# A change to a kernel

A Trainium2 kernel in Tile for eight cores. Each change is traced through the code before it is run; then its result is given, and at the end why.

## The inputs

From the reference program:

~~~python
kernel_name = 'mk_adj_resnorm_d1_adj_r2_d3861d'
~~~

The reference program's inputs, by name, type and shape, before any split over the cores:

~~~text
x: bfloat16 [32, 256, 128]
adj: bfloat16 [32, 256, 256]
L0_gnn_w_se: bfloat16 [3, 128]
L0_gnn_b_se: bfloat16 [3]
L0_gnn_conv1_w: bfloat16 [128, 128, 1]
L0_gnn_bn1_g: bfloat16 [128]
L0_gnn_bn1_b: bfloat16 [128]
L0_gnn_bn1_m: bfloat16 [128]
L0_gnn_bn1_v: bfloat16 [128]
L0_gnn_conv2_w: bfloat16 [128, 128, 17]
L0_gnn_bn2_g: bfloat16 [128]
L0_gnn_bn2_b: bfloat16 [128]
L0_gnn_bn2_m: bfloat16 [128]
L0_gnn_bn2_v: bfloat16 [128]
L0_gnn_w_msg: bfloat16 [128, 128]
L0_gnn_b_msg: bfloat16 [128]
L0_gnn_w_ih: bfloat16 [384, 256]
L0_gnn_b_ih: bfloat16 [384]
L0_gnn_w_hh: bfloat16 [384, 128]
L0_gnn_b_hh: bfloat16 [384]
~~~

## The kernel

This version passes the check below.

~~~python
import concourse.bass as bass
import concourse.tile as tile
from concourse import mybir
from concourse.libnrt import PhysicalAddress, get_dma_mask_from_physical, logical_to_physical_core_id
from concourse.masks import make_identity
ACT = mybir.ActivationFunctionType
ALU = mybir.AluOpType
AX = mybir.AxisListType
BF = mybir.dt.bfloat16
F32 = mybir.dt.float32
I32 = mybir.dt.int32
NB, N, D, TAPS = 4, 256, 128, 17
T = NB * N
EPS = 1e-5
def input_shard_spec():
    eight = ("core_a", "core_b", "hbm")
    return {"x": (eight, None, None), "adj": (eight, None, None)}
def kernel(tc, ins, outs):
    nc = tc.nc
    I = {k.replace("L0_gnn_", ""): v for k, v in ins.items()}
    out = outs[0]
    ET = mybir.EngineType
    with (
        tc.sbuf_pool(name="sb", bufs=1) as P,
        tc.tile_pool(name="ps", bufs=1, space=bass.MemoryType.PSUM) as PS,
        nc.allow_non_contiguous_dma("bias columns"),
    ):
        y = P.tile([128, NB, 2, D], BF, name="y")
        gather = [P.tile([128, 8, 2 * D], BF, name=f"gather{b}") for b in range(NB)]
        with tc.manual_schedule(engines={ET.PE, ET.Activation, ET.DVE, ET.Pool, ET.SP}):
            compute(tc, nc, I, P, PS, y, gather, out)
def compute(tc, nc, I, P, PS, y, gather, out):
    V = nc.vector
    col = lambda a: a.rearrange("(g p) -> p g", p=128)
    xT = P.tile([128, T], BF, name="xT")
    nc.sync.dma_start_transpose(xT[:], I["x"].rearrange("b n d -> (b n) d"))
    cb = P.tile([128, 16], BF, name="cb")
    wse3 = P.tile([128, 3], BF, name="wse3")
    nc.scalar.dma_start(out=wse3[:], in_=I["w_se"].rearrange("c d -> d c"))
    w2 = P.tile([128, D, TAPS], BF, name="w2")
    for i in range(2):
        nc.scalar.dma_start(out=w2[:, 64 * i : 64 * i + 64, :], in_=I["conv2_w"][:, 64 * i : 64 * i + 64, :])
    ri = P.tile([128, 1], I32, name="ri")
    nc.gpsimd.iota(ri[:], [[0, 1]], base=0, channel_multiplier=1)
    nc.gpsimd.dma_start(out=cb[:, 0:1], in_=col(I["bn1_v"]))
    nc.gpsimd.dma_start(out=cb[:, 2:3], in_=col(I["bn1_g"]))
    nc.gpsimd.dma_start(out=cb[:, 4:5], in_=col(I["bn1_m"]))
    ident = P.tile([128, 128], BF, name="ident")
    make_identity(nc, ident[:])
    nc.gpsimd.dma_start(out=cb[:, 1:2], in_=col(I["bn2_v"]))
    w1T = P.tile([128, D], BF, name="w1T")
    nc.sync.dma_start_transpose(w1T[:], I["conv1_w"].rearrange("o i k -> o (i k)"))
    nc.sync.dma_start(out=cb[:, 6:7], in_=col(I["bn1_b"]))
    nc.sync.dma_start(out=cb[:, 3:4], in_=col(I["bn2_g"]))
    bmsg = P.tile([128, D], BF, name="bmsg")
    nc.sync.dma_start(out=bmsg[:], in_=I["b_msg"].rearrange("(r d) -> r d", r=1).broadcast_to([128, D]))
    warm = P.tile([128, 512], BF, name="warm")
    V.memset(warm[:], -1.0)
    mhalf = P.tile([128, 2], F32, name="mhalf")
    nc.gpsimd.memset(mhalf[:], -0.5)
    leps = P.tile([128, 1], F32, name="leps")
    nc.gpsimd.memset(leps[:], (EPS / D) ** 0.5)
    wa = P.tile([1, 1], F32, name="wa")
    nc.scalar.activation(wa[:], warm[0:1, 0:1], ACT.Exp)
    wp = PS.tile([128, 512], F32, name="wp", tag="c", bufs=2)
    def spin(n, cols=512):
        for _ in range(n):
            nc.tensor.matmul(wp[:, 0:cols], warm[:, 0:128], warm[:, 0:cols], start=True, stop=True)
    spin(6)
    rm = P.tile([128, 1], I32, name="rm")
    V.tensor_single_scalar(rm[:], ri[:], 31, op=ALU.bitwise_and)
    rf = P.tile([128, 1], F32, name="rf")
    V.tensor_copy(rf[:], rm[:])
    K = P.tile([128, 16], F32, name="K")
    kc = lambda i: K[:, i : i + 1]
    isS, g2, g5, g8, g11, neg, loN, cN, t1, cM, oneM, isS2 = [kc(i) for i in range(12)]
    V.tensor_single_scalar(isS, rf[:], 2.5, op=ALU.is_lt)
    V.tensor_single_scalar(g2, rf[:], 2.5, op=ALU.is_gt)
    V.tensor_single_scalar(g5, rf[:], 5.5, op=ALU.is_gt)
    V.tensor_single_scalar(g8, rf[:], 8.5, op=ALU.is_gt)
    V.tensor_single_scalar(g11, rf[:], 11.5, op=ALU.is_gt)
    V.tensor_scalar(neg, isS, 1.0, None, op0=ALU.subtract)
    V.tensor_sub(loN, g5, g8)
    V.tensor_sub(oneM, g2, g8)
    V.tensor_scalar(isS2, isS, 2.0, None, op0=ALU.mult)
    V.scalar_tensor_tensor(t1, g5, -1.0, loN, op0=ALU.mult, op1=ALU.subtract)
    V.tensor_scalar(cN, t1, 1.0, None, op0=ALU.add)
    V.scalar_tensor_tensor(t1, g11, -2.0, g8, op0=ALU.mult, op1=ALU.add)
    V.tensor_add(cM, t1, isS2)
    b1 = P.tile([128, 1], F32, name="b1")
    wS = P.tile([128, 11, 3], BF, name="wS")
    V.tensor_copy(wS[:], wse3[:].unsqueeze(1).broadcast_to([128, 11, 3]))
    wSf = wS[:].rearrange("p a c -> p (a c)")
    sp = PS.tile([128, N], F32, name="sp", tag="g", bufs=4)
    for b in range(NB):
        nc.tensor.matmul(sp[32 * b : 32 * b + 32, :], wSf[:, 0:32], xT[:, b * N : (b + 1) * N], start=True, stop=True)
    spin(2)
    wmT = P.tile([128, D], BF, name="wmT")
    nc.sync.dma_start_transpose(wmT[:], I["w_msg"][:, :])
    whT = P.tile([128, 3 * D], BF, name="whT")
    nc.sync.dma_start_transpose(whT[:], I["w_hh"][:, :])
    adjT = P.tile([128, 2, NB * N], BF, name="adjT")
    nc.sync.dma_start_transpose(adjT[:], I["adj"].rearrange("b n m -> (b n) m"))
    wiT = P.tile([128, 2, 3 * D], BF, name="wiT")
    nc.sync.dma_start_transpose(wiT[:], I["w_ih"][:, :])
    ve = P.tile([128, 2], F32, name="ve")
    rs = P.tile([128, 2], F32, name="rs")
    sc = P.tile([128, 2], F32, name="sc")
    bb = P.tile([128, 2], F32, name="bb")
    def bn_scale(i):
        k = slice(i, i + 1)
        nc.gpsimd.tensor_scalar(ve[:, k], cb[:, k], EPS, None, op0=ALU.add)
        nc.gpsimd.tensor_tensor(rs[:, k], ve[:, k], mhalf[:, k], op=ALU.pow)
        nc.gpsimd.tensor_mul(sc[:, k], cb[:, 2 + i : 3 + i], rs[:, k])
    bn_scale(0)
    cen = P.tile([128, 128], BF, name="cen")
    V.tensor_scalar(cen[:], ident[:], -1.0 / D, None, op0=ALU.add)
    cen2 = P.tile([128, 128], BF, name="cen2")
    V.tensor_scalar(cen2[:], cen[:], 2.0, None, op0=ALU.mult)
    cenm = P.tile([128, 128], BF, name="cenm")
    V.tensor_scalar(cenm[:], cen[:], -1.0, None, op0=ALU.mult)
    h = P.tile([128, NB, 2, N // 2], BF, name="h")
    hp = []
    for i in range(2):
        p = PS.tile([128, 512], F32, name="p1", tag="g", bufs=4)
        nc.tensor.matmul(p[:], w1T[:], xT[:, i * 512 : (i + 1) * 512], start=True, stop=True)
        hp.append(p)
    def conv1_out(i):
        nc.scalar.activation(h[:, 2 * i : 2 * i + 2].rearrange("p b c j -> p b j c"), hp[i][:].rearrange("p (b j c) -> p b j c", b=2, c=2), ACT.Relu, bias=b1[:], scale=sc[:, 0:1])
    sb = P.tile([128, N], BF, name="sbf")
    V.tensor_copy(sb[:], sp[:])
    u = P.tile([128, N], BF, name="u")
    V.tensor_scalar(u[:], sb[:], neg, isS, op0=ALU.mult, op1=ALU.add)
    pq = P.tile([128, N], F32, name="pq")
    V.tensor_mul(pq[:], u[:], sb[:])
    fh = P.tile([128, N], BF, name="fh")
    V.tensor_copy(fh[:], pq[:])
    tn = P.tile([128, N], F32, name="tn")
    tm = P.tile([128, N], F32, name="tm")
    nc.gpsimd.tensor_mul(b1[:], cb[:, 4:5], sc[:, 0:1])
    nc.gpsimd.tensor_sub(b1[:], cb[:, 6:7], b1[:])
    V.tensor_scalar(tn[:], pq[:], loN, g8, op0=ALU.mult, op1=ALU.add)
    nc.gpsimd.tensor_scalar(tm[:], pq[:], g11, oneM, op0=ALU.mult, op1=ALU.add)
    nc.gpsimd.dma_start(out=cb[:, 5:6], in_=col(I["bn2_m"]))
    nc.gpsimd.dma_start(out=cb[:, 7:8], in_=col(I["bn2_b"]))
    bn_scale(1)
    nc.gpsimd.dma_start(out=cb[:, 8:11], in_=col(I["b_ih"]))
    nc.gpsimd.dma_start(out=cb[:, 11:14], in_=col(I["b_hh"]))
    nc.gpsimd.tensor_mul(bb[:, 1:2], cb[:, 5:6], sc[:, 1:2])
    nc.gpsimd.tensor_sub(bb[:, 1:2], cb[:, 7:8], bb[:, 1:2])
    gb = P.tile([128, 4], F32, name="gb")
    def gate_bias():
        nc.gpsimd.tensor_add(gb[:, 0:2], cb[:, 8:10], cb[:, 11:13])
        nc.gpsimd.tensor_scalar(gb[:, 1:2], gb[:, 1:2], -1.0, None, op0=ALU.mult)
        nc.gpsimd.tensor_copy(gb[:, 2:3], cb[:, 10:11])
        nc.gpsimd.tensor_copy(gb[:, 3:4], cb[:, 13:14])
    fn = P.tile([128, N], BF, name="fn")
    fm = P.tile([128, N], BF, name="fm")
    conv1_out(0)
    w2T = P.tile([128, TAPS, D], BF, name="w2T")
    wP = P.tile([128, 9, D], BF, name="wP")
    wQ = P.tile([128, 9, D], BF, name="wQ")
    hs = P.tile([128, NB, N // 2], BF, name="hs")
    taps = list(range(0, TAPS, 2)) + list(range(1, TAPS, 2))
    for g, (k0, kn) in enumerate(((0, 5), (5, 4), (9, 4), (13, 4))):
        p = PS.tile([128, 5, D], BF, name="pw", **(dict(tag="t", bufs=2) if g < 2 else dict(tag="g", bufs=4)))
        for k in range(k0, k0 + kn):
            nc.tensor.transpose(p[:, k - k0, :], w2[:, :, taps[k]], ident[:])
        if g < 2:
            V.tensor_copy(w2T[:, k0 : k0 + kn, :], p[:, 0:kn, :])
            if g == 0:
                V.tensor_add(hs[:, 0:2], h[:, 0:2, 0, :], h[:, 0:2, 1, :])
        else:
            nc.scalar.copy(w2T[:, k0 : k0 + kn, :], p[:, 0:kn, :])
    conv1_out(1)
    V.tensor_sub(wP[:, 0:4, :], w2T[:, 9:13, :], w2T[:, 0:4, :])
    V.scalar_tensor_tensor(fn[:], fh[:], cN, tn[:], op0=ALU.mult, op1=ALU.add)
    V.tensor_sub(wP[:, 4:8, :], w2T[:, 13:17, :], w2T[:, 4:8, :])
    V.tensor_scalar(wP[:, 8, :], w2T[:, 8, :], -1.0, None, op0=ALU.mult)
    V.scalar_tensor_tensor(fm[:], fh[:], cM, tm[:], op0=ALU.mult, op1=ALU.add)
    V.tensor_sub(wQ[:, 1:9, :], w2T[:, 9:17, :], w2T[:, 1:9, :])
    V.tensor_scalar(wQ[:, 0, :], w2T[:, 0, :], -1.0, None, op0=ALU.mult)
    V.tensor_add(hs[:, 2:4], h[:, 2:4, 0, :], h[:, 2:4, 1, :])
    xc = P.tile([128, T], BF, name="xc")
    conv_p = {}
    H = N // 2
    def conv2(b0, nb, part):
        bs = slice(b0, b0 + nb)
        if part == "T":
            conv_p[b0] = (PS.tile([128, nb, H], F32, name="pT", tag="c", bufs=2), PS.tile([128, 2, nb, H], F32, name="pPQ", tag="c", bufs=2))
        pT, pPQ = conv_p[b0]
        if part == "T":
            dst, w, src = pT[:], w2T, hs[:, bs, :]
        else:
            c = "PQ".index(part)
            dst, w, src = pPQ[:, c], (wP, wQ)[c], h[:, bs, 1 - c, :]
        for m in range(-4, 5):
            lo, hi = max(0, -m), min(H, H - m)
            nc.tensor.matmul(dst[:, :, lo:hi], w[:, m + 4, :], src[:, :, lo + m : hi + m], start=(part != "Q" and m == -4), stop=(m == 4), skip_group_check=True)
    tx = {}
    def conv_t(b0, nb):
        t = P.tile([128, nb, H], F32, name="tsb", bufs=2)
        nc.scalar.activation(t[:], conv_p[b0][0][:], ACT.Identity, bias=bb[:, 1:2], scale=sc[:, 1:2])
        tx[b0] = P.tile([128, 2, nb, H], F32, name="tx", bufs=2)
        xv = xT[:, b0 * N : (b0 + nb) * N].rearrange("p (b j c) -> p c b j", b=nb, c=2)
        nc.gpsimd.tensor_add(tx[b0][:], xv, t[:].unsqueeze(1).broadcast_to([128, 2, nb, H]))
    def conv_out(b0, nb):
        a = P.tile([128, 2, nb, H], F32, name="ca", bufs=2)
        V.scalar_tensor_tensor(a[:], conv_p[b0][1][:], sc[:, 1:2], tx[b0][:], op0=ALU.mult, op1=ALU.add)
        nc.scalar.activation(
            xc[:, b0 * N : (b0 + nb) * N].rearrange("p (b j c) -> p c b j", b=nb, c=2), a[:], ACT.Relu
        )
    msg = P.tile([128, 8, D], BF, name="msg")
    def messages():
        for i in range(2):
            p = PS.tile([128, 4, D], F32, name="pm", tag="g", bufs=4)
            nc.tensor.matmul(p[:], ident[:], bmsg[:].unsqueeze(1).broadcast_to([128, 4, D]), start=True, stop=False, skip_group_check=True)
            for c in range(4):
                k = 4 * i + c
                nc.tensor.matmul(p[:, c, :], xT[:, k * 128 : (k + 1) * 128], wmT[:], start=False, stop=True, skip_group_check=True)
            if i == 0:
                nc.scalar.activation(msg[:, 0:4, :], p[:], ACT.Relu)
            else:
                V.tensor_relu(msg[:, 4:8, :], p[:])
    xn = P.tile([128, T], BF, name="xn")
    am = P.tile([128, NB, 2, N], BF, name="am")
    def dist():
        ps = []
        for b in range(NB):
            p = PS.tile([128, 2, N], F32, name="pd", tag="g", bufs=4)
            ps.append(p)
        for mc in range(2):
            for b in range(NB):
                nc.tensor.matmul(
                    ps[b][:, mc, :],
                    fm[32 * b : 32 * b + 15, mc * 128 : (mc + 1) * 128],
                    fn[32 * b : 32 * b + 15, :],
                    start=True, stop=True,
                )
        for b in range(NB):
            e = P.tile([128, 2, N], BF, name="e", bufs=4)
            nc.scalar.activation(e[:], ps[b][:], ACT.Exp)
            V.tensor_mul(am[:, b], e[:], adjT[:, :, b * N : (b + 1) * N])
    def nmp(h):
        q = PS.tile([128, 2, N], F32, name="pn", tag="t", bufs=2)
        for i in range(2):
            b = 2 * h + i
            for mc in range(2):
                nc.tensor.matmul(q[:, i, :], msg[:, 2 * b + mc, :], am[:, b, mc, :], start=(i == 0 and mc == 0), stop=(mc == 1), skip_group_check=True)
        (nc.scalar.copy, V.tensor_copy)[h](xn[:, h * 512 : (h + 1) * 512], q[:].rearrange("p a n -> p (a n)"))
    G = lambda g: slice(g * D, (g + 1) * D)
    def mm(p, w, r, start, stop):
        nc.tensor.matmul(p, w, r, start=start, stop=stop, skip_group_check=True)
    class Piece:
        def __init__(self, b, c=None):
            self.b, self.c = b, c
            self.n = N if c is None else N // 2
            self.ts = slice(b * N, (b + 1) * N) if c is None else slice(b * N + c, (b + 1) * N, 2)
    def gru_pre(o):
        o.A = PS.tile([128, 2, o.n], F32, name="pA", tag="g", bufs=4)
        o.B = PS.tile([128, 2, o.n], F32, name="pB", tag="g", bufs=4)
        r, hn, gn, z = o.A[:, 0, :], o.A[:, 1, :], o.B[:, 0, :], o.B[:, 1, :]
        mm(r, whT[:, G(0)], xT[:, o.ts], True, False)
        mm(hn, whT[:, G(2)], xT[:, o.ts], False, True)
        mm(z, whT[:, G(1)], xT[:, o.ts], True, False)
        mm(r, wiT[:, 1, G(0)], xn[:, o.ts], False, False)
        mm(gn, wiT[:, 1, G(2)], xn[:, o.ts], False, False)
        mm(z, wiT[:, 1, G(1)], xn[:, o.ts], False, False)
    def gru_post(*os):
        for o in os:
            mm(o.A[:, 0, :], wiT[:, 0, G(0)], xc[:, o.ts], False, True)
        for o in os:
            mm(o.B[:, 1, :], wiT[:, 0, G(1)], xc[:, o.ts], False, True)
            mm(o.B[:, 0, :], wiT[:, 0, G(2)], xc[:, o.ts], False, True)
    def gate(*os):
        for o in os:
            o.r = P.tile([128, o.n], BF, name="r", bufs=2)
            nc.scalar.activation(o.r[:], o.A[:, 0, :], ACT.Sigmoid, bias=gb[:, 0:1])
        for o in os:
            o.z = P.tile([128, o.n], BF, name="omz", bufs=2)
            nc.scalar.activation(o.z[:], o.B[:, 1, :], ACT.Sigmoid, bias=gb[:, 1:2], scale=-1.0)
        for o in os:
            o.v = P.tile([128, o.n], F32, name="v", bufs=2)
            V.scalar_tensor_tensor(o.v[:], o.A[:, 1, :], gb[:, 3:4], o.r[:], op0=ALU.add, op1=ALU.mult)
        for o in os:
            V.tensor_add(o.v[:], o.B[:, 0, :], o.v[:])
    def cand(o):
        o.m = P.tile([128, o.n], BF, name="n", bufs=2)
        nc.scalar.activation(o.m[:], o.v[:], ACT.Tanh, bias=gb[:, 2:3])
    def early(o):
        o.w = P.tile([128, o.n], BF, name="w", bufs=2)
        V.tensor_mul(o.w[:], o.z[:], xT[:, o.ts])
    def late(o):
        o.t = P.tile([128, o.n], BF, name="tt", bufs=2)
        V.tensor_mul(o.t[:], o.z[:], o.m[:])
    def blend(o):
        d = P.tile([128, o.n], BF, name="d", bufs=2)
        V.tensor_sub(d[:], o.m[:], xT[:, o.ts])
        o.t = P.tile([128, o.n], BF, name="tt", bufs=2)
        V.tensor_mul(o.t[:], o.z[:], d[:])
    def ln_x(o):
        o.cs = range(2) if o.c is None else [o.c]
        o.q = PS.tile([128, len(o.cs), D], F32, name="py", tag="c" if o.b == 3 else "t", bufs=2)
        for i, c in enumerate(o.cs):
            nc.tensor.matmul(o.q[:, i, :], xT[:, o.b * N + c : (o.b + 1) * N : 2], cen2[:], start=(i == 0), stop=False, skip_group_check=True)
    def ln_w(o):
        nk = len(o.cs)
        for i in range(nk):
            nc.tensor.matmul(o.q[:, i, :], o.w[:, i::nk], cenm[:], start=False, stop=False, skip_group_check=True)
    def ln_t(o):
        nk = len(o.cs)
        for i in range(nk):
            nc.tensor.matmul(o.q[:, i, :], o.t[:, i::nk], cen[:], start=False, stop=True, skip_group_check=True)
    def ln_stat(o):
        nk = len(o.cs)
        ss = P.tile([128, nk], F32, name="ss", bufs=2)
        for i in range(nk):
            j = P.tile([128, D], BF, name="junk", bufs=2)
            nc.scalar.activation(j[:], o.q[:, i, :], ACT.Square, bias=leps[:], scale=D**-0.5, accum_out=ss[:, i : i + 1])
        o.g = P.tile([128, nk], F32, name="gl", bufs=2)
        nc.gpsimd.tensor_tensor(o.g[:], ss[:], mhalf[:, 0:nk], op=ALU.pow)
    def ln_out(o):
        if o.c is None:
            V.tensor_mul(y[:, o.b], o.q[:], o.g[:].unsqueeze(2).broadcast_to([128, 2, D]))
        else:
            V.tensor_scalar(y[:, o.b, o.c, :], o.q[:, 0, :], o.g[:], None, op0=ALU.mult)
    conv2(0, 2, "T")
    conv2(0, 2, "P")
    dist()
    conv_t(0, 2)
    gate_bias()
    messages()
    nc.scalar.activation(wa[:], warm[0:1, 0:1], ACT.Sigmoid)
    conv2(0, 2, "Q")
    nmp(0)
    conv_out(0, 2)
    nmp(1)
    with tc.collective(replica_groups=[list(range(8))], shared_outs=[g[:] for g in gather], sems=NB) as cc:
        out_v = out.rearrange("(r b) (p c) d -> b p r (c d)", r=8, c=2)
        def send(b, parts, sem):
            y_v = y[:, b].rearrange("p c d -> p (c d)")
            for arm in tc.SwitchCoreId([mybir.EngineType.Pool, mybir.EngineType.SP]):
                rank = arm.logical % 8
                phys = lambda r: logical_to_physical_core_id(arm.logical - rank + r, arm.node_id_4, trn_type="TRN2")
                masks = [get_dma_mask_from_physical(phys(r), phys(0)) for r in range(1, 8)]
                if rank:
                    root = PhysicalAddress.from_phys(phys(0), node_id=arm.node_id_4)
                    for i in range(parts):
                        cols = slice(i * 2 * D // parts, (i + 1) * 2 * D // parts)
                        cc.remote_dma(gather[b][:, rank, cols], y_v[:, cols], remote_sem=cc.sems[sem + i], pid=root.pnc, routing_id=root.rid, dma_engine_mask=masks[rank - 1])
                else:
                    if b == 0:
                        cc.wait_entry_barrier(synchronizes=[g[:] for g in gather])
                    inc = sum(bin(m).count("1") for m in masks)
                    nc.sync.dma_start(out=out_v[b, :, 0], in_=y_v)
                    for i in range(parts):
                        cc.wait_inc(cc.sems[sem + i], inc, acquire=[gather[b][:]])
                    nc.sync.dma_start(out=out_v[b, :, 1:8], in_=gather[b][:, 1:8, :])
        o0, o1, o2, o3 = (Piece(b) for b in range(NB))
        gru_pre(o0)
        gru_pre(o1)
        gru_post(o0, o1)
        gate(o0, o1)
        ln_x(o0)
        ln_x(o1)
        conv2(2, 1, "T")
        conv_t(2, 1)
        conv2(2, 1, "P")
        conv2(2, 1, "Q")
        cand(o0)
        cand(o1)
        blend(o0)
        conv_out(2, 1)
        blend(o1)
        gru_pre(o2)
        ln_t(o0)
        conv2(3, 1, "T")
        ln_stat(o0)
        gru_post(o2)
        gate(o2)
        conv_t(3, 1)
        ln_t(o1)
        ln_stat(o1)
        conv2(3, 1, "P")
        conv2(3, 1, "Q")
        ln_out(o0)
        send(0, 1, 0)
        cand(o2)
        conv_out(3, 1)
        blend(o2)
        ln_out(o1)
        send(1, 1, 1)
        gru_pre(o3)
        ln_x(o2)
        ln_x(o3)
        gru_post(o3)
        ln_t(o2)
        gate(o3)
        ln_stat(o2)
        early(o3)
        ln_w(o3)
        cand(o3)
        late(o3)
        ln_out(o2)
        send(2, 1, 2)
        ln_t(o3)
        ln_stat(o3)
        ln_out(o3)
        send(3, 1, 3)
~~~

## The check

Each version is built for the chip and then run in the instruction-level simulator with its race detector on. The run must end, and the outputs must be finite and agree with the reference within bounds. A version can fail by a data race, a semaphore race, a deadlock, NaN or inf, wrong values, a read of memory that it has not written, or a refusal by the build. The simulator fills memory that was never written with NaN and refuses most reads of bytes that still belong to an earlier tile. Tile gives a tile its slot at its first write; tiles of one tag take their slots in the order in which the code first writes them, while other ready work may be reordered; a deadlock over slots is found when the kernel is built.

## Change 1, to the kernel above

~~~diff
--- before.py
+++ after.py
@@ -32,11 +32,12 @@
 def compute(tc, nc, I, P, PS, y, gather, out):
     V = nc.vector
     col = lambda a: a.rearrange("(g p) -> p g", p=128)
+    cb = P.tile([128, 16], BF, name="cb")
     xT = P.tile([128, T], BF, name="xT")
     nc.sync.dma_start_transpose(xT[:], I["x"].rearrange("b n d -> (b n) d"))
-    cb = P.tile([128, 16], BF, name="cb")
     wse3 = P.tile([128, 3], BF, name="wse3")
     nc.scalar.dma_start(out=wse3[:], in_=I["w_se"].rearrange("c d -> d c"))
+    nc.scalar.dma_start(out=cb[:, 6:7], in_=col(I["bn1_b"]))
     w2 = P.tile([128, D, TAPS], BF, name="w2")
     for i in range(2):
         nc.scalar.dma_start(out=w2[:, 64 * i : 64 * i + 64, :], in_=I["conv2_w"][:, 64 * i : 64 * i + 64, :])
@@ -50,10 +51,17 @@
     nc.gpsimd.dma_start(out=cb[:, 1:2], in_=col(I["bn2_v"]))
     w1T = P.tile([128, D], BF, name="w1T")
     nc.sync.dma_start_transpose(w1T[:], I["conv1_w"].rearrange("o i k -> o (i k)"))
-    nc.sync.dma_start(out=cb[:, 6:7], in_=col(I["bn1_b"]))
     nc.sync.dma_start(out=cb[:, 3:4], in_=col(I["bn2_g"]))
     bmsg = P.tile([128, D], BF, name="bmsg")
     nc.sync.dma_start(out=bmsg[:], in_=I["b_msg"].rearrange("(r d) -> r d", r=1).broadcast_to([128, D]))
+    wmT = P.tile([128, D], BF, name="wmT")
+    nc.sync.dma_start_transpose(wmT[:], I["w_msg"][:, :])
+    adjT = P.tile([128, 2, NB * N], BF, name="adjT")
+    nc.sync.dma_start_transpose(adjT[:], I["adj"].rearrange("b n m -> (b n) m"))
+    whT = P.tile([128, 3 * D], BF, name="whT")
+    nc.sync.dma_start_transpose(whT[:], I["w_hh"][:, :])
+    wiT = P.tile([128, 2, 3 * D], BF, name="wiT")
+    nc.sync.dma_start_transpose(wiT[:], I["w_ih"][:, :])
     warm = P.tile([128, 512], BF, name="warm")
     V.memset(warm[:], -1.0)
     mhalf = P.tile([128, 2], F32, name="mhalf")
@@ -94,15 +102,6 @@
     sp = PS.tile([128, N], F32, name="sp", tag="g", bufs=4)
     for b in range(NB):
         nc.tensor.matmul(sp[32 * b : 32 * b + 32, :], wSf[:, 0:32], xT[:, b * N : (b + 1) * N], start=True, stop=True)
-    spin(2)
-    wmT = P.tile([128, D], BF, name="wmT")
-    nc.sync.dma_start_transpose(wmT[:], I["w_msg"][:, :])
-    whT = P.tile([128, 3 * D], BF, name="whT")
-    nc.sync.dma_start_transpose(whT[:], I["w_hh"][:, :])
-    adjT = P.tile([128, 2, NB * N], BF, name="adjT")
-    nc.sync.dma_start_transpose(adjT[:], I["adj"].rearrange("b n m -> (b n) m"))
-    wiT = P.tile([128, 2, 3 * D], BF, name="wiT")
-    nc.sync.dma_start_transpose(wiT[:], I["w_ih"][:, :])
     ve = P.tile([128, 2], F32, name="ve")
     rs = P.tile([128, 2], F32, name="rs")
     sc = P.tile([128, 2], F32, name="sc")
@@ -113,6 +112,10 @@
         nc.gpsimd.tensor_tensor(rs[:, k], ve[:, k], mhalf[:, k], op=ALU.pow)
         nc.gpsimd.tensor_mul(sc[:, k], cb[:, 2 + i : 3 + i], rs[:, k])
     bn_scale(0)
+    nc.gpsimd.tensor_mul(b1[:], cb[:, 4:5], sc[:, 0:1])
+    nc.gpsimd.tensor_sub(b1[:], cb[:, 6:7], b1[:])
+    nc.gpsimd.dma_start(out=cb[:, 5:6], in_=col(I["bn2_m"]))
+    nc.gpsimd.dma_start(out=cb[:, 7:8], in_=col(I["bn2_b"]))
     cen = P.tile([128, 128], BF, name="cen")
     V.tensor_scalar(cen[:], ident[:], -1.0 / D, None, op0=ALU.add)
     cen2 = P.tile([128, 128], BF, name="cen2")
@@ -127,6 +130,7 @@
         hp.append(p)
     def conv1_out(i):
         nc.scalar.activation(h[:, 2 * i : 2 * i + 2].rearrange("p b c j -> p b j c"), hp[i][:].rearrange("p (b j c) -> p b j c", b=2, c=2), ACT.Relu, bias=b1[:], scale=sc[:, 0:1])
+    conv1_out(0)
     sb = P.tile([128, N], BF, name="sbf")
     V.tensor_copy(sb[:], sp[:])
     u = P.tile([128, N], BF, name="u")
@@ -134,20 +138,14 @@
     pq = P.tile([128, N], F32, name="pq")
     V.tensor_mul(pq[:], u[:], sb[:])
     fh = P.tile([128, N], BF, name="fh")
-    V.tensor_copy(fh[:], pq[:])
     tn = P.tile([128, N], F32, name="tn")
     tm = P.tile([128, N], F32, name="tm")
-    nc.gpsimd.tensor_mul(b1[:], cb[:, 4:5], sc[:, 0:1])
-    nc.gpsimd.tensor_sub(b1[:], cb[:, 6:7], b1[:])
-    V.tensor_scalar(tn[:], pq[:], loN, g8, op0=ALU.mult, op1=ALU.add)
+    bn_scale(1)
     nc.gpsimd.tensor_scalar(tm[:], pq[:], g11, oneM, op0=ALU.mult, op1=ALU.add)
-    nc.gpsimd.dma_start(out=cb[:, 5:6], in_=col(I["bn2_m"]))
-    nc.gpsimd.dma_start(out=cb[:, 7:8], in_=col(I["bn2_b"]))
-    bn_scale(1)
+    nc.gpsimd.tensor_mul(bb[:, 1:2], cb[:, 5:6], sc[:, 1:2])
+    nc.gpsimd.tensor_sub(bb[:, 1:2], cb[:, 7:8], bb[:, 1:2])
     nc.gpsimd.dma_start(out=cb[:, 8:11], in_=col(I["b_ih"]))
     nc.gpsimd.dma_start(out=cb[:, 11:14], in_=col(I["b_hh"]))
-    nc.gpsimd.tensor_mul(bb[:, 1:2], cb[:, 5:6], sc[:, 1:2])
-    nc.gpsimd.tensor_sub(bb[:, 1:2], cb[:, 7:8], bb[:, 1:2])
     gb = P.tile([128, 4], F32, name="gb")
     def gate_bias():
         nc.gpsimd.tensor_add(gb[:, 0:2], cb[:, 8:10], cb[:, 11:13])
@@ -156,7 +154,7 @@
         nc.gpsimd.tensor_copy(gb[:, 3:4], cb[:, 13:14])
     fn = P.tile([128, N], BF, name="fn")
     fm = P.tile([128, N], BF, name="fm")
-    conv1_out(0)
+    spin(1)
     w2T = P.tile([128, TAPS, D], BF, name="w2T")
     wP = P.tile([128, 9, D], BF, name="wP")
     wQ = P.tile([128, 9, D], BF, name="wQ")
@@ -166,21 +164,21 @@
         p = PS.tile([128, 5, D], BF, name="pw", **(dict(tag="t", bufs=2) if g < 2 else dict(tag="g", bufs=4)))
         for k in range(k0, k0 + kn):
             nc.tensor.transpose(p[:, k - k0, :], w2[:, :, taps[k]], ident[:])
-        if g < 2:
+        if g == 0:
             V.tensor_copy(w2T[:, k0 : k0 + kn, :], p[:, 0:kn, :])
-            if g == 0:
-                V.tensor_add(hs[:, 0:2], h[:, 0:2, 0, :], h[:, 0:2, 1, :])
+            V.tensor_add(hs[:, 0:2], h[:, 0:2, 0, :], h[:, 0:2, 1, :])
+            V.tensor_copy(fh[:], pq[:])
         else:
             nc.scalar.copy(w2T[:, k0 : k0 + kn, :], p[:, 0:kn, :])
     conv1_out(1)
+    V.tensor_scalar(tn[:], pq[:], loN, g8, op0=ALU.mult, op1=ALU.add)
+    V.scalar_tensor_tensor(fm[:], fh[:], cM, tm[:], op0=ALU.mult, op1=ALU.add)
+    V.scalar_tensor_tensor(fn[:], fh[:], cN, tn[:], op0=ALU.mult, op1=ALU.add)
     V.tensor_sub(wP[:, 0:4, :], w2T[:, 9:13, :], w2T[:, 0:4, :])
-    V.scalar_tensor_tensor(fn[:], fh[:], cN, tn[:], op0=ALU.mult, op1=ALU.add)
     V.tensor_sub(wP[:, 4:8, :], w2T[:, 13:17, :], w2T[:, 4:8, :])
     V.tensor_scalar(wP[:, 8, :], w2T[:, 8, :], -1.0, None, op0=ALU.mult)
-    V.scalar_tensor_tensor(fm[:], fh[:], cM, tm[:], op0=ALU.mult, op1=ALU.add)
     V.tensor_sub(wQ[:, 1:9, :], w2T[:, 9:17, :], w2T[:, 1:9, :])
     V.tensor_scalar(wQ[:, 0, :], w2T[:, 0, :], -1.0, None, op0=ALU.mult)
-    V.tensor_add(hs[:, 2:4], h[:, 2:4, 0, :], h[:, 2:4, 1, :])
     xc = P.tile([128, T], BF, name="xc")
     conv_p = {}
     H = N // 2
@@ -200,7 +198,7 @@
     tx = {}
     def conv_t(b0, nb):
         t = P.tile([128, nb, H], F32, name="tsb", bufs=2)
-        nc.scalar.activation(t[:], conv_p[b0][0][:], ACT.Identity, bias=bb[:, 1:2], scale=sc[:, 1:2])
+        nc.gpsimd.tensor_scalar(t[:], conv_p[b0][0][:], sc[:, 1:2], bb[:, 1:2], op0=ALU.mult, op1=ALU.add)
         tx[b0] = P.tile([128, 2, nb, H], F32, name="tx", bufs=2)
         xv = xT[:, b0 * N : (b0 + nb) * N].rearrange("p (b j c) -> p c b j", b=nb, c=2)
         nc.gpsimd.tensor_add(tx[b0][:], xv, t[:].unsqueeze(1).broadcast_to([128, 2, nb, H]))
@@ -213,7 +211,7 @@
     msg = P.tile([128, 8, D], BF, name="msg")
     def messages():
         for i in range(2):
-            p = PS.tile([128, 4, D], F32, name="pm", tag="g", bufs=4)
+            p = PS.tile([128, 4, D], F32, name="pm", tag="t", bufs=2)
             nc.tensor.matmul(p[:], ident[:], bmsg[:].unsqueeze(1).broadcast_to([128, 4, D]), start=True, stop=False, skip_group_check=True)
             for c in range(4):
                 k = 4 * i + c
@@ -247,7 +245,7 @@
             b = 2 * h + i
             for mc in range(2):
                 nc.tensor.matmul(q[:, i, :], msg[:, 2 * b + mc, :], am[:, b, mc, :], start=(i == 0 and mc == 0), stop=(mc == 1), skip_group_check=True)
-        (nc.scalar.copy, V.tensor_copy)[h](xn[:, h * 512 : (h + 1) * 512], q[:].rearrange("p a n -> p (a n)"))
+        V.tensor_copy(xn[:, h * 512 : (h + 1) * 512], q[:].rearrange("p a n -> p (a n)"))
     G = lambda g: slice(g * D, (g + 1) * D)
     def mm(p, w, r, start, stop):
         nc.tensor.matmul(p, w, r, start=start, stop=stop, skip_group_check=True)
@@ -325,15 +323,16 @@
         else:
             V.tensor_scalar(y[:, o.b, o.c, :], o.q[:, 0, :], o.g[:], None, op0=ALU.mult)
     conv2(0, 2, "T")
+    conv_t(0, 2)
+    messages()
+    dist()
     conv2(0, 2, "P")
-    dist()
-    conv_t(0, 2)
+    V.tensor_add(hs[:, 2:4], h[:, 2:4, 0, :], h[:, 2:4, 1, :])
+    conv2(0, 2, "Q")
     gate_bias()
-    messages()
     nc.scalar.activation(wa[:], warm[0:1, 0:1], ACT.Sigmoid)
-    conv2(0, 2, "Q")
+    conv_out(0, 2)
     nmp(0)
-    conv_out(0, 2)
     nmp(1)
     with tc.collective(replica_groups=[list(range(8))], shared_outs=[g[:] for g in gather], sems=NB) as cc:
         out_v = out.rearrange("(r b) (p c) d -> b p r (c d)", r=8, c=2)
~~~

### Trace

1. The hunks, in order.
- `cb` is created before `xT`; the DMA of `bn1_b` into `cb[:, 6:7]` moves from the SP queue to the Activation queue, after `wse3`.
- The transposes `wmT`, `adjT`, `whT`, `wiT` move up on SP, before `warm`; `adjT` now precedes `whT`. `spin(2)` goes.
- The `b1` multiply and subtract and the DMAs of `cb[:, 5:6]` and `cb[:, 7:8]` move to directly after `bn_scale(0)`.
- `conv1_out(0)` moves up, before `sb`.
- `fh` copy, `tn`, `bn_scale(1)`, the `bb` pair and the `b_ih`/`b_hh` DMAs are reordered; `spin(1)` is added.
- In the tap loop only g == 0 is evacuated by Vector; g == 1 goes to `nc.scalar.copy`. `fh` is written there.
- `tn`, `fm`, `fn` are reordered after `conv1_out(1)`; `hs[:, 2:4]` leaves for the tail section.
- `conv_t`: the Activation `Identity` becomes `nc.gpsimd.tensor_scalar(t[:], conv_p[b0][0][:], ...)`.
- `messages()`: tag "g" with 4 buffers becomes tag "t" with 2.
- `nmp`: both copies on Vector.
- The order of calls becomes conv2 T, conv_t, messages, dist, conv2 P, hs, conv2 Q, gate_bias, Sigmoid, conv_out, nmp.

2. `cb` column 6. Writer: `nc.scalar.dma_start(out=cb[:, 6:7], in_=col(I["bn1_b"]))`. Reader: `nc.gpsimd.tensor_sub(b1[:], cb[:, 6:7], b1[:])`, later in the code. Columns 4 and 0 and 2 are loaded by Pool DMAs earlier in the code. The dependency is traced from the tile accesses, so the reader waits for the DMA. Closed for these columns.

3. Moved transposes. All four remain on `nc.sync`, with `xT` and `w1T` also there, so there is one transposing stream, and no second descriptor stream transposes. Readers `wmT` (messages), `adjT` (dist), `whT` and `wiT` (gru) all come later under the same names. Closed.

4. `bn_scale(1)` now runs after `pq` in the code. It reads `cb[:, 1:2]` (Pool DMA), `cb[:, 3:4]` (`bn2_g`, SP DMA) and `mhalf`. `bb` then reads columns 5 and 7, whose DMAs were issued after `b1`. Each writer precedes its reader in the code. `gate_bias` reads columns 8 to 13, with DMAs still earlier. Closed.

5. `conv1_out(0)` earlier: it reads `hp[0]`, `b1` and `sc[:, 0:1]`. `hp` is filled by the loop just above the definition, and `b1` is written above that. It writes `h[:, 0:2]`; the reader `V.tensor_add(hs[:, 0:2], ...)` comes later. Closed.

6. `fh`, `tn`, `fm`, `fn`. `fh` is copied in the g == 0 arm, `tn` after the loop, and `tm` on Pool before it. `fm` reads `fh`, `cM`, `tm`; `fn` reads `fh`, `cN`, `tn`. `isS`, `neg` and the other constants are unchanged. Removing them from their old place leaves no reader between. Closed.

7. The tap groups. g = 0: slots 0..4; g = 1: 5..8; g = 2: 9..12; g = 3: 13..16. All 17 slots of `w2T` are written before `wP[:, 0:4]` reads 9..12 and 0..3. g = 1 by ScalarE reads a bf16 PSUM tile, which that engine may do. Closed.

8. PSUM slots. Tags: "c" 2, "g" 4, "t" 2, hence eight banks. Tag "c": `wp`, then `pT(0)`, `pPQ(0)`. Sizes: `pT` for nb = 2 is 2 × 128 × 4 = 1024 bytes; `pPQ` is 2048 bytes. The added `spin(1)` writes `wp` before `pT`, and at that point only `wp` holds a "c" slot. `pPQ` is created in part "T" but first written in part "P".

9. Tag "g": `sp`, two `p1`, two `pw` (g = 2, 3), four `pd`, then `pA`/`pB`. The fourth allocation takes the last free slot; the fifth waits on `sp`, released by `V.tensor_copy(sb[:], sp[:])`, which is earlier in the code. The `pd` tiles wait on `p1[0]`, `p1[1]` and the two `pw`, all freed by earlier ScalarE work. Taking `pm` out of "g" shortens this chain.

10. Tag "t": `pw` g = 0, `pw` g = 1, then `pm` twice, then `pn` twice, then `py`. `pm[0]` waits on the Vector copy of g = 0 and `pm[1]` on the Scalar copy of g = 1. `pn(0)` waits on `pm[0]`, freed by the Scalar Relu, and `pn(1)` on `pm[1]`, freed by Vector `tensor_relu`. Could a queue order close a cycle? On Scalar the Relu precedes the Exps; on Vector the relu precedes the `am` multiplies; on PE messages precede dist. No cycle appears. Closed.

11. `hs[:, 2:4]` is now added after `conv2(0, 2, "P")`; its first reader is `conv2(2, 1, "T")`, inside the collective. The writer comes first. `h[:, 2:4]` is written by `conv1_out(1)`. Closed.

12. The order of P and Q: `pPQ[:, 0]` takes `start=True` at m = -4 in part "P"; "Q" starts with False. P's first matmul clears the whole 2 KiB bank, so Q overwrites at first touch. Between them now only a Vector add on `hs` stands. Is m = -4 a partial range, `lo = 4`? The remaining columns have clear bits, so the first matmul onto them overwrites. This is as before. Closed.

13. The new `conv_t`. The line is
`nc.gpsimd.tensor_scalar(t[:], conv_p[b0][0][:], sc[:, 1:2], bb[:, 1:2], op0=ALU.mult, op1=ALU.add)`.
What memory is the input in? `conv_p[b0] = (PS.tile([128, nb, H], F32, name="pT", tag="c", bufs=2), ...)`, and `PS` is `tc.tile_pool(name="ps", bufs=1, space=bass.MemoryType.PSUM)`. So the first operand is a PSUM tile.
The engine is named explicitly as Pool, so no automatic choice of engine can redirect it. The Trainium skill's PSUM page states that GpSimd cannot touch PSUM and that any GpSimd instruction with a PSUM operand fails the back end's verifier with "GPSIMD Instructions cannot access PSUM". The GPSIMD engine reference likewise gives PSUM access as none.
The other operands are legal: `t` is an SBUF F32 tile, `sc` and `bb` are [128, 1] F32 in SBUF. Does some path avoid the call? `conv_t(0, 2)` is called unconditionally, then `conv_t(2, 1)` and `conv_t(3, 1)`. All three put the PSUM operand on Pool. The finding follows: this instruction is not allowed by the hardware rules.

14. Do the other Pool instructions touch PSUM? `tx` addition reads `xT` and `t`, both SBUF; `ln_stat` uses `ss` and `mhalf`, SBUF. Only the new line does.

15. `nmp` on Vector reads `q`, [128, 2, 256] F32, one 2 KiB bank, and writes bf16 `xn` in SBUF: one PSUM input, legal. Closed.

16. Weighing: the reorderings, the tag move and the PSUM groups close on the code. The one fault is the Pool read of `pT` in `conv_t`, certain on every schedule, and it is met when the kernel is built, before any value is computed. The forecast is a refusal by the build.

Verdict before the run: the build refuses it (chance of passing: 3 in 100).

### Result

The version was refused by the build.

~~~text
ValueError: I-281 (InstTensorScalarPtr): ins[0], tensor 'pT_269', is in PSUM, which the Pool engine (nc.gpsimd) cannot read or write, and the compiler refuses it. Issue this instruction on nc.vector or nc.scalar, or give it a tensor in SBUF
~~~

## Trying a fix

Step 13 found this fault: `ins[0]`, tensor `pT_269`, is `conv_p[b0][0]` from the PSUM pool `PS`, read by `nc.gpsimd.tensor_scalar`. The repair must supply an engine that reads PSUM; `V` does, and keeps the work off Activation, as the change intends. Step 14 holds: no other Pool line needs mending.

~~~diff
--- before.py
+++ after.py
@@ -199,5 +199,5 @@
     def conv_t(b0, nb):
         t = P.tile([128, nb, H], F32, name="tsb", bufs=2)
-        nc.gpsimd.tensor_scalar(t[:], conv_p[b0][0][:], sc[:, 1:2], bb[:, 1:2], op0=ALU.mult, op1=ALU.add)
+        V.tensor_scalar(t[:], conv_p[b0][0][:], sc[:, 1:2], bb[:, 1:2], op0=ALU.mult, op1=ALU.add)
         tx[b0] = P.tile([128, 2, nb, H], F32, name="tx", bufs=2)
         xv = xT[:, b0 * N : (b0 + nb) * N].rearrange("p (b j c) -> p c b j", b=nb, c=2)
~~~

`V.tensor_scalar` has one PSUM input, two SBUF scalars and an SBUF output, all legal, and computes the same scale and bias. The new risk is Vector's queue: each `conv_t` now waits there for its part "T" on PE. Those matmuls need only earlier Vector work, and the "c", "g" and "t" slots are freed by earlier readers, so no cycle appears. A fault hidden behind the refusal remains possible but looks unlikely. Chance of passing: 90 in 100.

The patched version passed the check.

The run confirms that Vector may read `pT` in `conv_t` and that no second fault shows in the simulator; the patched version was not run on a chip. The patch cures the fault and gives up only placing this step on Pool. The forecast's "need only earlier Vector work" is false: the part "T" matmuls also read the `w2T` group g = 1, written by `nc.scalar.copy`. The other hunks passed only together.

## Why change 1 failed

The deciding rule is that GpSimd has no access to PSUM; the refusal states it, and so does the Trainium skill's PSUM page. Before the change `nc.scalar.activation`, on an engine that reads PSUM, brought `pT` into `t` in SBUF, so the Pool addition into `tx` had SBUF operands only.

On a chip. The build refuses this version, so no program exists and nothing reaches a chip.

The trace in hindsight. The forecast was right. Step 13 decided it, by following `conv_p[b0][0]` to the PSUM pool and the engine to `nc.gpsimd`; step 14 rightly found no other Pool access to PSUM. The patched version passed with the other hunks unchanged, so in the simulator they hold together; none was tested alone.

To carry over. When a change moves an instruction to `nc.gpsimd`, trace every operand back to the pool that made it; a tile from a PSUM pool is refused on that engine.
